# A change to a kernel

A Trainium2 kernel in Tile for eight cores. Each change is traced through the code before it is run; then its result is given, and at the end why.

## The inputs

From the reference program:

~~~python
kernel_name = 'mk_adj_resnorm_d1_adj_r2_9a4d7a'
_drawn_inputs = setup_float32
def setup_float32(seed: int=0):
    np.random.seed(seed)
    _w = jnp.asarray
    def _rec_inputs():
        import jax
        import jax.numpy as jnp
        _gk = jax.random.key(0)
        x = -0.0005207 + 1.001 * jax.random.normal(jax.random.fold_in(_gk, 1), (8, 1024, 64), jnp.float32)
        _a = jax.random.bernoulli(jax.random.fold_in(_gk, 2), 0.0078125, (1024, 1024))
        _a = jnp.logical_or(_a, jnp.swapaxes(_a, -1, -2))
        _a = jnp.logical_or(_a, jnp.eye(1024, dtype=bool))
        _af = _a.astype(jnp.float32)
        _af = _af * jax.random.uniform(jax.random.fold_in(_gk, 3), (1024, 1024), jnp.float32, 0.05, 1)
        adj = _af
        return (x, adj)
    x, adj = _rec_inputs()
    def _L0_gnn_setup():
        import jax, jax.numpy as jnp
        import numpy as np
        B, N, C_IN, C_OUT = (16, 1024, 64, 64)
        key = jax.random.key(0)
        ks = jax.random.split(key, 7)
        scale = 1.0 / np.sqrt(C_IN)
        return {'x': jax.random.normal(ks[0], (B, N, C_IN), dtype=jnp.float32), 'adj': jax.random.uniform(ks[1], (N, N), dtype=jnp.float32), 'Wq': jax.random.normal(ks[2], (C_OUT, C_IN), dtype=jnp.float32) * scale, 'bq': jax.random.normal(ks[3], (C_OUT,), dtype=jnp.float32) * scale, 'Wk': jax.random.normal(ks[4], (C_OUT, C_IN), dtype=jnp.float32) * scale, 'bk': jax.random.normal(ks[5], (C_OUT,), dtype=jnp.float32) * scale, 'Wv': jax.random.normal(ks[6], (C_OUT, C_IN), dtype=jnp.float32) * scale}
    _L0_gnn_all = _L0_gnn_setup()
    _L0_gnn_in = {k: v for k, v in _L0_gnn_all.items() if k in ('Wq', 'bq', 'Wk', 'bk', 'Wv')}
    del _L0_gnn_all
    return {'x': x, 'adj': adj, 'L0_gnn_Wq': _L0_gnn_in['Wq'], 'L0_gnn_bq': _L0_gnn_in['bq'], 'L0_gnn_Wk': _L0_gnn_in['Wk'], 'L0_gnn_bk': _L0_gnn_in['bk'], 'L0_gnn_Wv': _L0_gnn_in['Wv']}
def setup_float32(seed=0):
    import zlib
    import numpy as np
    out = dict(_drawn_inputs(seed))
    spreads = {}
    factors = {}
    for name, (base, spread) in spreads.items():
        noise = np.random.default_rng([zlib.crc32(name.encode()), seed]).standard_normal(out[name].shape)
        drawn = base * np.exp(spread * noise) if base else spread * noise
        out[name] = jnp.asarray(drawn.astype(out[name].dtype))
    for name, factor in factors.items():
        out[name] = (out[name] * factor).astype(out[name].dtype)
    return out
def setup_inputs():
    return {k: jnp.asarray(v).astype(jnp.bfloat16) for k, v in setup_float32(0).items()}
~~~

## The kernel

This version passes the check below.

~~~python
from concourse import bass, mybir
from concourse.replica_groups import get_dma_mask_from_physical, logical_to_physical_core_id
from concourse.libnrt import PhysicalAddress
BF = mybir.dt.bfloat16
F32 = mybir.dt.float32
ALU = mybir.AluOpType
ACT = mybir.ActivationFunctionType
AX = mybir.AxisListType
ENG = mybir.EngineType
def input_shard_spec():
    return {}
def route_to_rank0(arm):
    dst = logical_to_physical_core_id(arm.logical - arm.logical % 8)
    return PhysicalAddress.from_phys(dst), get_dma_mask_from_physical(arm.pa.phys, dst)
def batch_of(rank):
    return rank & 1 | (rank & 2) << 1 | (rank & 4) >> 1
def kernel(tc, ins, outs):
    nc = tc.nc
    LIMIT = 1e30
    VECTOR_SUMS = (0, 1, 4)
    out = outs[0]
    x, adj = ins["x"], ins["adj"]
    wq_d, wk_d, wv_d, bk_d = (ins["L0_gnn_" + n] for n in ("Wq", "Wk", "Wv", "bk"))
    groups = [list(range(8))]
    with (
        tc.sbuf_pool(name="sb", bufs=1) as sb,
        tc.psum_pool(name="ps_s", bufs=3) as ps_s,
        tc.psum_pool(name="ps_m", bufs=2) as ps_m,
    ):
        xb = sb.tile([128, 8, 64], BF, name="xb")
        adjr = sb.tile([128, 1024], BF, name="adjr")
        X = sb.tile([128, 8, 8, 64], BF, name="X")
        w = sb.tile([128, 3, 64], BF, name="w")
        bk = sb.tile([128, 1], BF, name="bk")
        nc.scalar.dma_start(out=w[0:64, 1], in_=wq_d[:, :])
        adj_v = adj.rearrange("(p r) k -> r p k", r=8)
        for arm in tc.SwitchCoreId([ENG.SP], n=128):
            rank = arm.logical % 8
            nc.sync.dma_start(out=xb[:], in_=x[batch_of(rank)].rearrange("(p t) c -> p t c", t=8))
            nc.sync.dma_start(out=w[0:64, 0], in_=wk_d[:, :])
            nc.sync.dma_start(out=bk[0:64], in_=bk_d[:].unsqueeze(1))
            nc.sync.dma_start(out=adjr[:], in_=adj_v[rank])
        for i in (0, 2, 1, 3):
            b = batch_of(2 * i)
            nc.sync.dma_start(out=X[:, 2 * i:2 * i + 2], in_=x.rearrange("b (p t) c -> p b t c", t=8)[:, b:b + 2])
        ident = sb.tile([128, 128], BF, name="ident")
        nc.gpsimd.memset(ident[:], 0.0)
        nc.gpsimd.affine_select(out=ident[:], in_=ident[:], compare_op=ALU.not_equal, fill=1.0,
                                base=0, pattern=[[-1, 128]], channel_multiplier=1)
        cen = sb.tile([64, 64], BF, name="cen")
        nc.gpsimd.memset(cen[:], -1.0 / 64)
        nc.gpsimd.affine_select(out=cen[:], in_=cen[:], compare_op=ALU.not_equal, fill=63.0 / 64,
                                base=0, pattern=[[-1, 64]], channel_multiplier=1)
        cen2 = sb.tile([128, 128], BF, name="cen2")
        nc.gpsimd.memset(cen2[:], 0.0)
        nc.gpsimd.memset(cen2[0:64, 0:64], -1.0 / 64)
        nc.gpsimd.memset(cen2[64:128, 64:128], -1.0 / 64)
        nc.gpsimd.affine_select(out=cen2[:], in_=cen2[:], compare_op=ALU.not_equal, fill=63.0 / 64,
                                base=0, pattern=[[-1, 128]], channel_multiplier=1)
        sq = [sb.tile([128, 4, 65], F32, name=f"sq{h}") for h in range(2)]
        for h in range(2):
            nc.gpsimd.memset(sq[h][:, :, 64], 1e-5)
        nc.gpsimd.dma_start(out=w[0:64, 2], in_=wv_d[:, :])
        wvc = sb.tile([128, 128], BF, name="wvc")
        nc.gpsimd.memset(wvc[:], 0.0)
        warm = sb.tile([128, 512], BF, name="warm")
        ones = sb.tile([128, 128], BF, name="ones")
        nc.gpsimd.memset(ones[:], 1.0)
        M = sb.tile([128, 128], BF, name="M")
        gb = sb.tile([128, 1], F32, name="gb")
        xT = sb.tile([128, 512], BF, name="xT")
        gT = sb.tile([128, 1024], BF, name="gT")
        aT = sb.tile([128, 8, 128], BF, name="aT")
        tsend = sb.tile([128, 8, 64], BF, name="tsend")
        tT = sb.tile([128, 2, 128], BF, name="tT")
        td = sb.tile([128, 4, 64], BF, name="td")
        flat = [sb.tile([128, 256], F32, name=f"flat{h}") for h in range(2)]
        eps = sb.tile([128, 1], F32, name="eps")
        nc.gpsimd.memset(eps[:], 1e-5)
        tlast = sb.tile([128, 64], F32, name="tlast")
        trecv = sb.tile([128, 8, 64], BF, name="trecv")
        P = sb.tile([128, 8, 1024], BF, name="P")
        nmax = sb.tile([128, 8], F32, name="nmax")
        rsum = sb.tile([128, 8], F32, name="rsum")
        rinv = sb.tile([128, 8], F32, name="rinv")
        ts = sb.tile([128, 8, 64], BF, name="ts")
        copy = sb.tile([128, 1024], BF, name="copy")
        junk = sb.tile([128, 1024], BF, name="junk")
        S = {}
        def scores(r):
            if r not in S:
                S[r] = ps_s.tile([128, 1024], F32, tag="S", name="S")
            at = 128 * (0, 1, 4, 5, 2, 3, 6, 7)[r]
            for h in range(2):
                rows = slice(64 * h, 64 * h + 64)
                nc.tensor.matmul(S[r][:, 512 * h:512 * h + 512], lhsT=gT[rows, at:at + 128], rhs=xT[rows, :],
                                 start=True, stop=True)
        def rowmax(r):
            nc.vector.tensor_reduce(nmax[:, r:r + 1], S[r][:, 0:128], axis=AX.X, op=ALU.max, negate=True)
        def exps(r):
            nc.scalar.activation(P[:, r], S[r][:], ACT.Exp, bias=nmax[:, r:r + 1],
                                 accum_out=None if r in VECTOR_SUMS else rsum[:, r:r + 1])
        def rowsum(r):
            nc.vector.tensor_scalar(out=junk[:], in0=P[:, r], scalar1=1.0, scalar2=0.0, op0=ALU.mult, op1=ALU.add,
                                    accum_out=rsum[:, r:r + 1])
        def scale(eng, r):
            eng.tensor_scalar(out=ts[:, r], in0=trecv[:, r], scalar1=rinv[:, r:r + 1], scalar2=None, op0=ALU.mult)
        def norm(eng, r0, r1):
            nc.vector.reciprocal(rinv[:, r0:r1], rsum[:, r0:r1])
            for r in range(r0, r1):
                scale(eng, r)
        def pv(r, last=3, lhs=ts, rhs=None):
            for h in range(2):
                nc.tensor.matmul(U[64 * h:64 * h + 64, :], lhsT=lhs[:, r], rhs=(P[:, r] if rhs is None else rhs)[:, 512 * h:512 * h + 512],
                                 start=r == 0, stop=r == last)
        with tc.manual_schedule(engines={ENG.PE, ENG.Activation, ENG.DVE}):
            nc.scalar.preload_act_table_set("natural_log_exp_and_others")
            nc.vector.memset(warm[:], 0.0)
            pz = ps_m.tile([128, 512], F32, tag="m", name="pz")
            def fill(dst, n, cols=512):
                for _ in range(n):
                    nc.tensor.matmul(dst[:, 0:cols], lhsT=warm[:, 0:128], rhs=warm[:, 0:cols], start=True, stop=True)
            fill(pz[:], 4)
            fill(pz[:], 1, 256)
            px = [ps_s.tile([128, 2, 512], BF, tag="S", name=f"px{i}") for i in range(2)]
            def transpose_x(i):
                for t in range(4):
                    half = slice(64 * (t // 2), 64 * (t // 2) + 64)
                    nc.tensor.transpose(px[i][half, 0, 128 * (t % 2):128 * (t % 2) + 128], xb[:, 4 * i + t], ident[:])
                nc.vector.tensor_copy(out=xT[:, 256 * i:256 * i + 256], in_=px[i][:, 0, 0:256])
            transpose_x(0)
            pm = ps_s.tile([128, 2, 512], F32, tag="S", name="pm")
            for h in range(2):
                half = slice(64 * h, 64 * h + 64)
                nc.tensor.matmul(pm[half, 0, 0:64], lhsT=w[0:64, 0], rhs=w[0:64, 1], start=True, stop=True)
            nc.scalar.copy(M[:].rearrange("p (a b) -> p a b", a=2), pm[:, 0, 0:64].unsqueeze(1).broadcast_to([128, 2, 64]))
            transpose_x(1)
            for h in range(2):
                half = slice(64 * h, 64 * h + 64)
                nc.tensor.matmul(pm[half, 1, 0:1], lhsT=w[0:64, 1], rhs=bk[0:64], start=True, stop=True)
            nc.scalar.copy(gb[:], pm[:, 1, 0:1])
            pg0 = ps_m.tile([128, 512], F32, tag="m", name="pg0")
            nc.tensor.matmul(pg0[:, 0:128], lhsT=M[0:64, :], rhs=xT[0:64, 0:128], start=True, stop=True)
            nc.vector.tensor_scalar(out=gT[:, 0:128], in0=pg0[:, 0:128], scalar1=gb[:], scalar2=None, op0=ALU.add)
            pg = [ps_s.tile([128, 512], F32, tag="S", name=f"pg{i + 1}") for i in range(2)]
            nc.tensor.matmul(pg[0][:, 0:384], lhsT=M[0:64, :], rhs=xT[0:64, 128:512], start=True, stop=True)
            nc.tensor.matmul(pg[1][:], lhsT=M[64:128, :], rhs=xT[64:128, :], start=True, stop=True)
            nc.vector.tensor_scalar(out=gT[:, 128:512], in0=pg[0][:, 0:384], scalar1=gb[:], scalar2=None, op0=ALU.add)
            nc.scalar.activation(gT[:, 512:1024], pg[1][:], ACT.Identity, bias=gb[:])
            nc.tensor.matmul(pg0[:, 128:256], lhsT=gT[0:64, 0:128], rhs=xT[0:64, 0:128], start=True, stop=True)
            nc.vector.tensor_reduce(nmax[:, 0:1], pg0[:, 128:256], axis=AX.X, op=ALU.max, negate=True)
            scores(0)
            ad = adjr[:].rearrange("p (q t) -> p t q", t=8)
            pa = []
            def transpose_adj(i):
                pa.append(ps_m.tile([128, 4, 128], BF, tag="m", name=f"pa{i}"))
                for t in range(4):
                    nc.tensor.transpose(pa[i][:, t], ad[:, 4 * i + t], ident[:])
            exps(0)
            scores(1)
            rowmax(1)
            scores(2)
            exps(1)
            transpose_adj(0)
            rowmax(2)
            rowsum(0)
            nc.vector.tensor_copy(out=aT[:, 0:4], in_=pa[0][:])
            transpose_adj(1)
            nc.vector.tensor_copy(out=aT[:, 4:8], in_=pa[1][:])
            pt = [ps_m.tile([128, 512], F32, tag="m", name=f"pt{i}") for i in range(2)]
            part = [slice(0, 6), slice(6, 8)]
            def tmat(i):
                for t in range(8):
                    nc.tensor.matmul(pt[i][:, 0:64 * (part[i].stop - part[i].start)], lhsT=aT[:, t], rhs=X[:, part[i], t, :],
                                     start=t == 0, stop=t == 7)
            def evacuate_t(i):
                nc.vector.tensor_copy(out=tsend[:, part[i]].rearrange("p r f -> p (r f)"),
                                      in_=pt[i][:, 0:64 * (part[i].stop - part[i].start)])
            scores(3)
            rowmax(3)
            exps(2)
            scores(4)
            rowsum(1)
            rowmax(4)
            exps(3)
            tmat(0)
            nc.vector.reciprocal(rinv[:, 0:1], rsum[:, 0:1])
            nc.vector.tensor_scalar(out=copy[:], in0=P[:, 0], scalar1=rinv[:, 0:1], scalar2=None, op0=ALU.mult)
            evacuate_t(0)
            scores(5)
            rowmax(5)
            tmat(1)
            evacuate_t(1)
            with tc.collective(replica_groups=groups, shared_outs=[trecv[:]], sems=1) as cc:
                inc = cc.remote_dma_broadcast_einops(trecv[:], tsend[:], remote_sem=cc.sems[0],
                                                     rearrange="R P S F -> S P R F")
                cc.wait_inc(cc.sems[0], inc, acquire=[trecv[:]])
            pw = ps_m.tile([128, 512], F32, tag="m", name="pw")
            for h in range(2):
                half = slice(64 * h, 64 * h + 64)
                nc.tensor.matmul(pw[half, 0:64], lhsT=w[0:64, 2], rhs=cen[:], start=True, stop=True)
            tt = ps_m.tile([128, 1024], BF, tag="m", name="tt")
            U = ps_m.tile([128, 512], F32, tag="m", name="U")
            tp = ps_m.tile([128, 4, 64], F32, tag="m", name="tp")
            halves = [slice(0, 64), slice(64, 128)]
            def residual(h):
                for c in range(2):
                    at = 128 * (2 * h + c)
                    for half in halves:
                        nc.tensor.matmul(po[h][half, c], lhsT=xT[:, at + half.start:at + half.stop], rhs=cen2[:],
                                         start=c == 0, stop=False, skip_group_check=True)
            for half in halves:
                nc.vector.tensor_copy(out=wvc[half, half], in_=pw[half, 0:64])
            scores(6)
            rowmax(6)
            exps(4)
            nc.vector.reciprocal(rinv[:, 1:4], rsum[:, 1:4])
            exps(5)
            scores(7)
            rowmax(7)
            exps(6)
            rowsum(4)
            po = [ps_s.tile([128, 2, 2, 64], F32, tag="S", name=f"po{h}") for h in range(2)]
            residual(0)
            for j in range(2):
                for i in range(2):
                    nc.tensor.transpose(tt[halves[i], 128 * j:128 * j + 128], trecv[:, 4 + 2 * j + i], ident[:])
            scale(nc.vector, 1)
            scale(nc.gpsimd, 2)
            scale(nc.vector, 3)
            nc.vector.tensor_copy(out=tT[:].rearrange("p j m -> p (j m)"), in_=tt[:, 0:256])
            pv(0, lhs=trecv, rhs=copy)
            pv(1)
            for j in range(2):
                for half in halves:
                    nc.tensor.matmul(tp[half, 2 * j:2 * j + 2].rearrange("p r f -> p (r f)"), lhsT=tT[:, j, half], rhs=wvc[:], start=True, stop=True)
            pv(2)
            pv(3)
            residual(1)
            exps(7)
            def direct(r, h):
                for c in range(2):
                    for l in range(2):
                        n = 512 * l + 128 * (2 * h + c)
                        nc.tensor.matmul(po[h][:, c, l], lhsT=P[:, r, n:n + 128], rhs=td[:, r - 4], start=False, stop=False, skip_group_check=True)
            def project(h):
                for c in range(2):
                    nc.tensor.matmul(po[h][:, c].rearrange("p l f -> p (l f)"), lhsT=uT[h][:, 128 * c:128 * c + 128], rhs=wvc[:],
                                     start=False, stop=False, skip_group_check=True)
            uT = [sb.tile([128, 256], BF, name=f"uT{h}") for h in range(2)]
            nc.vector.reciprocal(rinv[:, 4:7], rsum[:, 4:7])
            nc.vector.tensor_copy(out=tlast[:], in_=tp[:, 3])
            nc.vector.tensor_tensor(out=td[:, 0:3], in0=tp[:, 0:3], in1=rinv[:, 4:7].unsqueeze(2).broadcast_to([128, 3, 64]), op=ALU.mult)
            for r in range(4, 7):
                direct(r, 0)
            for h in range(2):
                nc.scalar.copy(uT[h][:], U[:, 256 * h:256 * h + 256])
            project(0)
            fine = sb.tile([128, 8], BF, name="fine")
            count = sb.tile([1, 1], mybir.dt.int32, name="count")
            safe = ps_s.tile([128, 1024], F32, tag="S", name="safe")
            nc.vector.reciprocal(rinv[:, 7:8], rsum[:, 7:8])
            nc.vector.tensor_scalar(out=fine[:], in0=rsum[:], scalar1=LIMIT, scalar2=None, op0=ALU.is_le)
            nc.vector.tensor_scalar(out=td[:, 3], in0=tlast[:], scalar1=rinv[:, 7:8], scalar2=None, op0=ALU.mult)
            direct(7, 0)
            nc.tensor.matmul(safe[:, 0:8], lhsT=ones[:], rhs=fine[:], start=True, stop=True)
            nc.vector.tensor_reduce(count[:], safe[0:1, 0:8], axis=AX.X, op=ALU.min)
            for r in range(4, 7):
                direct(r, 1)
            project(1)
            direct(7, 1)
            every = sb.tile([128, 2, 8, 256], BF, name="every")
            yo = [sb.tile([128, 256], BF, name=f"yo{h}") for h in range(2)]
            var = [sb.tile([128, 4], F32, name=f"var{h}") for h in range(2)]
            lnv = [sb.tile([128, 4], F32, name=f"lnv{h}") for h in range(2)]
            rstd = [sb.tile([128, 4], F32, name=f"rstd{h}") for h in range(2)]
            ov = out.rearrange("b (p h t) c -> h p b (t c)", h=2, t=4)
            with tc.collective(replica_groups=groups, shared_outs=[every[:]], sems=4) as cc:
                def squares(h):
                    return po[h][:].rearrange("p c l f -> p (c l) f")
                def square(h):
                    nc.scalar.activation(sq[h][:, :, 0:64], po[h][:].rearrange("p c l f -> p (c l) f"), ACT.Square, scale=0.125)
                    nc.vector.tensor_reduce(var[h][:], sq[h][:], axis=AX.X, op=ALU.add)
                def square_vector(h):
                    nc.scalar.activation(sq[h][:, 2:4, 0:64], po[h][:, 1], ACT.Square, scale=0.125)
                def square_scalar(h):
                    for l in range(2):
                        nc.scalar.activation(sq[h][:, l, 0:64], po[h][:, 0, l], ACT.Square, scale=0.125, accum_out=var[h][:, l:l + 1])
                    nc.scalar.activation(lnv[h][:, 0:2], var[h][:, 0:2], ACT.Ln, bias=eps[:])
                def reduce(h):
                    nc.vector.tensor_reduce(var[h][:, 2:4], sq[h][:, 2:4], axis=AX.X, op=ALU.add)
                    nc.scalar.activation(lnv[h][:, 2:4], var[h][:, 2:4], ACT.Ln)
                def rsqrt(h):
                    nc.scalar.activation(rstd[h][:], lnv[h][:], ACT.Exp, scale=-0.5)
                def output(eng, h, z):
                    eng.tensor_tensor(out=yo[h][:].rearrange("p (l c f) -> p c l f", l=2, c=2), in0=z,
                                      in1=rstd[h][:].rearrange("p (c l) -> p c l", c=2).unsqueeze(3).broadcast_to([128, 2, 2, 64]), op=ALU.mult)
                square_vector(0)
                square_scalar(0)
                reduce(0)
                square_vector(1)
                rsqrt(0)
                output(nc.vector, 0, po[0][:])
                square_scalar(1)
                reduce(1)
                rsqrt(1)
                output(nc.vector, 1, po[1][:])
                ok = nc.values_load(count[:], engines=[ENG.PE, ENG.Activation, ENG.Pool, ENG.DVE])
                with tc.If(ok < 128):
                    for r in range(8):
                        S[r] = safe
                        scores(r)
                        nc.vector.tensor_reduce(nmax[:, r:r + 1], safe[:], axis=AX.X, op=ALU.max, negate=True)
                        exps(r)
                        if r in VECTOR_SUMS:
                            rowsum(r)
                        norm(nc.vector, r, r + 1)
                        pv(r, last=7)
                    for h in range(2):
                        nc.scalar.copy(uT[h][:], U[:, 256 * h:256 * h + 256])
                        residual(h)
                        project(h)
                        square(h)
                        nc.scalar.activation(lnv[h][:], var[h][:], ACT.Ln)
                        rsqrt(h)
                        nc.vector.tensor_copy(out=flat[h][:], in_=po[h][:].rearrange("p c l f -> p (c l f)"))
                        output(nc.gpsimd, h, flat[h][:].rearrange("p (c l f) -> p c l f", c=2, l=2))
                for arm in tc.SwitchCoreId([ENG.Pool, ENG.SP], n=128):
                    rank = arm.logical % 8
                    if not rank:
                        cc.wait_entry_barrier(synchronizes=[every[:]])
                    if rank:
                        pa0, mask = route_to_rank0(arm)
                        b = batch_of(rank)
                        for h in range(2):
                            cc.remote_dma(every[:, h, b], yo[h][:], remote_sem=cc.sems[b // 4 * 2 + h],
                                          pid=pa0.pnc, routing_id=pa0.rid, dma_engine_mask=mask)
                    else:
                        n_inc = [0, 0]
                        for s in range(1, 8):
                            a = logical_to_physical_core_id(arm.logical + s)
                            n_inc[batch_of(s) // 4] += get_dma_mask_from_physical(a, arm.pa.phys).bit_count()
                        for h in range(2):
                            (nc.gpsimd if h else nc.sync).dma_start(out=ov[h][:, 0], in_=yo[h][:])
                            for k in range(2):
                                slots = slice(4 * k + (k == 0), 4 * k + 4)
                                cc.wait_inc(cc.sems[2 * k + h], n_inc[k], acquire=[every[:, h, slots]])
                                nc.sync.dma_start(out=ov[h][:, slots], in_=every[:, h, slots])
~~~

## The check

Each version is built for the chip and then run in the instruction-level simulator with its race detector on. The run must end, and the outputs must be finite and agree with the reference within bounds. A version can fail by a data race, a semaphore race, a deadlock, NaN or inf, wrong values, a read of memory that it has not written, or a refusal by the build. The simulator fills memory that was never written with NaN and refuses most reads of bytes that still belong to an earlier tile. Tile gives a tile its slot at its first write; tiles of one tag take their slots in the order in which the code first writes them, while other ready work may be reordered; a deadlock over slots is found when the kernel is built.

## Change 1, to the kernel above

~~~diff
--- before.py
+++ after.py
@@ -57,9 +57,7 @@
         nc.gpsimd.memset(cen2[64:128, 64:128], -1.0 / 64)
         nc.gpsimd.affine_select(out=cen2[:], in_=cen2[:], compare_op=ALU.not_equal, fill=63.0 / 64,
                                 base=0, pattern=[[-1, 128]], channel_multiplier=1)
-        sq = [sb.tile([128, 4, 65], F32, name=f"sq{h}") for h in range(2)]
-        for h in range(2):
-            nc.gpsimd.memset(sq[h][:, :, 64], 1e-5)
+        sq = [sb.tile([128, 4, 64], F32, name=f"sq{h}") for h in range(2)]
         nc.gpsimd.dma_start(out=w[0:64, 2], in_=wv_d[:, :])
         wvc = sb.tile([128, 128], BF, name="wvc")
         nc.gpsimd.memset(wvc[:], 0.0)
@@ -207,8 +205,8 @@
                 for c in range(2):
                     at = 128 * (2 * h + c)
                     for half in halves:
-                        nc.tensor.matmul(po[h][half, c], lhsT=xT[:, at + half.start:at + half.stop], rhs=cen2[:],
-                                         start=c == 0, stop=False, skip_group_check=True)
+                        nc.tensor.matmul(po[h][half, c, 0:128], lhsT=xT[:, at + half.start:at + half.stop], rhs=cen2[:],
+                                         start=True, stop=False, skip_group_check=True)
             for half in halves:
                 nc.vector.tensor_copy(out=wvc[half, half], in_=pw[half, 0:64])
             scores(6)
@@ -220,7 +218,7 @@
             rowmax(7)
             exps(6)
             rowsum(4)
-            po = [ps_s.tile([128, 2, 2, 64], F32, tag="S", name=f"po{h}") for h in range(2)]
+            po = [ps_s.tile([128, 2, 512], F32, tag="S", name=f"po{h}") for h in range(2)]
             residual(0)
             for j in range(2):
                 for i in range(2):
@@ -242,10 +240,10 @@
                 for c in range(2):
                     for l in range(2):
                         n = 512 * l + 128 * (2 * h + c)
-                        nc.tensor.matmul(po[h][:, c, l], lhsT=P[:, r, n:n + 128], rhs=td[:, r - 4], start=False, stop=False, skip_group_check=True)
+                        nc.tensor.matmul(po[h][:, c, 64 * l:64 * l + 64], lhsT=P[:, r, n:n + 128], rhs=td[:, r - 4], start=False, stop=False, skip_group_check=True)
             def project(h):
                 for c in range(2):
-                    nc.tensor.matmul(po[h][:, c].rearrange("p l f -> p (l f)"), lhsT=uT[h][:, 128 * c:128 * c + 128], rhs=wvc[:],
+                    nc.tensor.matmul(po[h][:, c, 0:128], lhsT=uT[h][:, 128 * c:128 * c + 128], rhs=wvc[:],
                                      start=False, stop=False, skip_group_check=True)
             uT = [sb.tile([128, 256], BF, name=f"uT{h}") for h in range(2)]
             nc.vector.reciprocal(rinv[:, 4:7], rsum[:, 4:7])
@@ -271,40 +269,40 @@
             direct(7, 1)
             every = sb.tile([128, 2, 8, 256], BF, name="every")
             yo = [sb.tile([128, 256], BF, name=f"yo{h}") for h in range(2)]
+            z = [sb.tile([128, 128], F32, name=f"z{h}") for h in range(2)]
             var = [sb.tile([128, 4], F32, name=f"var{h}") for h in range(2)]
             lnv = [sb.tile([128, 4], F32, name=f"lnv{h}") for h in range(2)]
             rstd = [sb.tile([128, 4], F32, name=f"rstd{h}") for h in range(2)]
             ov = out.rearrange("b (p h t) c -> h p b (t c)", h=2, t=4)
             with tc.collective(replica_groups=groups, shared_outs=[every[:]], sems=4) as cc:
-                def squares(h):
-                    return po[h][:].rearrange("p c l f -> p (c l) f")
-                def square(h):
-                    nc.scalar.activation(sq[h][:, :, 0:64], po[h][:].rearrange("p c l f -> p (c l) f"), ACT.Square, scale=0.125)
-                    nc.vector.tensor_reduce(var[h][:], sq[h][:], axis=AX.X, op=ALU.add)
+                def block(h):
+                    return po[h][:, :, 0:128].rearrange("p c (l f) -> p c l f", l=2)
                 def square_vector(h):
-                    nc.scalar.activation(sq[h][:, 2:4, 0:64], po[h][:, 1], ACT.Square, scale=0.125)
+                    nc.vector.tensor_copy(out=z[h][:], in_=po[h][:, 1, 0:128])
+                    for l in range(2):
+                        zl = z[h][:, 64 * l:64 * l + 64]
+                        nc.vector.scalar_tensor_tensor(out=sq[h][:, 2 + l], in0=zl, scalar=1.0 / 64, in1=zl, op0=ALU.mult, op1=ALU.mult,
+                                                       accum_out=var[h][:, 2 + l:3 + l])
                 def square_scalar(h):
                     for l in range(2):
-                        nc.scalar.activation(sq[h][:, l, 0:64], po[h][:, 0, l], ACT.Square, scale=0.125, accum_out=var[h][:, l:l + 1])
-                    nc.scalar.activation(lnv[h][:, 0:2], var[h][:, 0:2], ACT.Ln, bias=eps[:])
-                def reduce(h):
-                    nc.vector.tensor_reduce(var[h][:, 2:4], sq[h][:, 2:4], axis=AX.X, op=ALU.add)
-                    nc.scalar.activation(lnv[h][:, 2:4], var[h][:, 2:4], ACT.Ln)
+                        nc.scalar.activation(sq[h][:, l], block(h)[:, 0, l], ACT.Square, scale=0.125, accum_out=var[h][:, l:l + 1])
+                def log(h):
+                    nc.scalar.activation(lnv[h][:], var[h][:], ACT.Ln, bias=eps[:])
                 def rsqrt(h):
                     nc.scalar.activation(rstd[h][:], lnv[h][:], ACT.Exp, scale=-0.5)
                 def output(eng, h, z):
                     eng.tensor_tensor(out=yo[h][:].rearrange("p (l c f) -> p c l f", l=2, c=2), in0=z,
                                       in1=rstd[h][:].rearrange("p (c l) -> p c l", c=2).unsqueeze(3).broadcast_to([128, 2, 2, 64]), op=ALU.mult)
+                square_scalar(0)
                 square_vector(0)
-                square_scalar(0)
-                reduce(0)
+                log(0)
+                rsqrt(0)
+                square_scalar(1)
                 square_vector(1)
-                rsqrt(0)
-                output(nc.vector, 0, po[0][:])
-                square_scalar(1)
-                reduce(1)
+                output(nc.vector, 0, block(0))
+                log(1)
                 rsqrt(1)
-                output(nc.vector, 1, po[1][:])
+                output(nc.vector, 1, block(1))
                 ok = nc.values_load(count[:], engines=[ENG.PE, ENG.Activation, ENG.Pool, ENG.DVE])
                 with tc.If(ok < 128):
                     for r in range(8):
@@ -320,10 +318,11 @@
                         nc.scalar.copy(uT[h][:], U[:, 256 * h:256 * h + 256])
                         residual(h)
                         project(h)
-                        square(h)
-                        nc.scalar.activation(lnv[h][:], var[h][:], ACT.Ln)
+                        square_scalar(h)
+                        square_vector(h)
+                        log(h)
                         rsqrt(h)
-                        nc.vector.tensor_copy(out=flat[h][:], in_=po[h][:].rearrange("p c l f -> p (c l f)"))
+                        nc.vector.tensor_copy(out=flat[h][:].rearrange("p (c n) -> p c n", c=2), in_=po[h][:, :, 0:128])
                         output(nc.gpsimd, h, flat[h][:].rearrange("p (c l f) -> p c l f", c=2, l=2))
                 for arm in tc.SwitchCoreId([ENG.Pool, ENG.SP], n=128):
                     rank = arm.logical % 8
~~~

### Trace

1. Hunks in order.
 - `sq` shrinks from `[128, 4, 65]` to `[128, 4, 64]`, and the memset of 1e-5 into column 64 goes.
 - `residual` writes `po[h][half, c, 0:128]`, with `start=True` for both values of `c`.
 - `po` becomes `[128, 2, 512]` F32 under tag "S".
 - `direct` and `project` index `po` by bank and column.
 - New SBUF tiles `z[h]`, `[128, 128]` F32. `squares`, `square` and `reduce` go; `block`, `log` and a vector-engine `square_vector` come.
 - The tail call order is rewritten.
 - The fallback inside `tc.If` uses the new helpers and a reshaped `flat` copy.

2. PSUM size. `po[h]` takes 2*512*4 = 4096 bytes per partition, two banks. The slot of tag "S" was already 4096 bytes, since `S` is `[128, 1024]` F32. Three such slots make 6 banks and the two one-bank slots of `ps_m` make 8. Nothing grows.

3. Slot order under "S". First writes still run S5, S6, S7, po0 in `residual(0)`, po1 in `residual(1)`, then `safe`. po0 needs S5 released, whose readers `rowmax(5)` and `exps(5)` precede it. po1 needs S6, read last by `exps(6)`. `safe` needs S7, read last by `exps(7)`, which is issued before the `safe` matmul. None of those readers waits on po, so there is no cycle.

4. Could `start=True` on `c = 1` erase the sums of `c = 0`? The PSUM page of the Trainium skill states that a starting matmul clears written bits over its whole 2 KiB bank on the quadrants it writes. `c = 0` starts at byte 0 and `c = 1` at byte 2048, so the banks differ. Within a bank, half 0:64 covers quadrants 0 and 1, and half 64:128 covers quadrants 2 and 3. No clear hits another's bits. The old flag `c == 0` would have left bank 1 with stale bits; the new one begins both banks properly.

5. Accumulation. `residual(0)` sets the bits of columns 0..127 in both banks on all four quadrants. `direct(4, 0)` with c=0, l=0 reads `P[:, 4, 0:128]` and adds into columns 0..63; with c=1, l=1, n = 512 + 128 = 640, it adds into columns 64..127 of bank 1. `direct(6, 0)` is alike, `project(0)` adds a 128-column product per bank, and `direct(7, 0)` ends it. For h=1, c=1, l=1, n = 512 + 384 = 896 and the slice ends at 1024. Every column read later lies in 0..127, all written. Columns 128..511 are never read: `block` slices `0:128`, `square_vector` slices `0:128`, and so does the `flat` copy.

6. Matmul shapes. In `residual` the lhsT has 64 columns, giving 64 output partitions, and `cen2` gives 128 columns, matching `[64, 128]`. All use K=128, so two row tiles never share a bank.

7. Does `block(h)` have the right order? `po[h][:, :, 0:128]` split as `(l f)` gives p, c, l, f with steps 512, 64, 1. That matches the `p c l f` view of `yo`, and `rstd` viewed as `(c l)`: columns 0,1 are c=0 and columns 2,3 are c=1. `square_scalar` fills `var` 0 and 1 from bank 0; `square_vector` fills 2 and 3 from bank 1. Consistent.

8. Operands of the new vector instructions. The copy takes one PSUM input of 128 F32 and writes `z`. `scalar_tensor_tensor` then has both inputs in SBUF, the same slice `zl` starting at partition 0, so the rule on two SBUF inputs in different quadrants and the limit of one PSUM input are both met. Output `sq[h][:, 2 + l]` is `[128, 64]` F32. Its accumulator output is `[128, 1]` F32. The same-engine read of `z` after the copy needs a wait, and that is a tracked access of an ordinary tile.

9. What does the accumulator compute here? In `rowsum` the existing `tensor_scalar` uses `op1=ALU.add` with its accumulator, while this instruction has `op1=ALU.mult`. If the accumulation followed `op1`, the result would be a product of 64 squares and `rstd` would be badly wrong. If it sums, the result is sum(z*z)/64, which is what `scale=0.125` squared gives on the scalar engine. For `tensor_scalar` the second slot may double as the reduction, but here `op1` must combine with the tensor `in1`, so it is not free to name the reduction. The Trainium skill does not say which operator this form reduces with; a sum is the natural reading, and this remains the open risk.

10. Epsilon. The removed memset supplied 64's-column 1e-5 for `var` 2:4, and the old `Ln` on those had no bias. Now `log` applies `bias=eps[:]` to all four columns, and `eps` is set by `nc.gpsimd.memset(eps[:], 1e-5)`. The fallback too uses `log`, so epsilon appears once everywhere. No remaining line reads column 64 of `sq`.

11. Names. `square(h)`, `reduce(h)` and `squares` have no remaining callers. The parameter `z` of `output` hides the list only inside that function, and `square_vector` reads the list. `log` is local.

12. Order at the tail. Scalar engine: squares 0, `log(0)`, `rsqrt(0)`, squares 1, `log(1)`, `rsqrt(1)`. Vector engine: `square_vector(0)`, `square_vector(1)`, `output` 0, `output` 1. `log(0)` waits for `square_vector(0)`, which waits only for matmuls; `output` 0 waits for `rsqrt(0)`; `log(1)` waits for `square_vector(1)`, which precedes `output` 0 on its queue. All edges point forward, so no deadlock.

13. Bank conflicts. While the scalar engine reads bank 0 of `po[0]`, the vector engine reads bank 1. `output` 0 reads both banks of `po[0]`, but follows `rsqrt(0)`, hence the scalar squares by data. Meanwhile the scalar engine is on `po[1]`, another slot. TensorE writing `po[1]` in `direct(7, 1)` touches neither bank of `po[0]`. Every cross-engine pair on one bank is ordered.

14. Writes to `var[h]` from two engines go to disjoint columns, and `log` reads all four after both writers.

15. Fallback. `residual(h)` restarts both banks, `project` adds, both squares run, and the `flat` copy maps `[128, 2, 128]` onto 256 contiguous elements in c, l, f order, as the following view expects. The copy and `square_scalar` both read bank 0 from two engines within one tensor, a pair that the tile framework serializes by bank.

16. SBUF grows by two 512-byte tiles less 32 bytes of `sq`, small.

17. Weighing. The addressing, flags, slots, epsilon and ordering all close. The riskiest new access is the accumulator of `scalar_tensor_tensor` into `var[h][:, 2 + l:3 + l]`; it closes if it sums, since `1.0 / 64` then matches 0.125 squared. A failure there would show as wrong values. The forecast is that the version passes.

Verdict before the run: it passes the check (chance of passing: 86 in 100).

### Result

The version passed the check.

## Why change 1 passed

A near version read memory that it had not written, or went out of bounds:

~~~text
concourse.bass_interp.WorkerFailure: Worker process crashed during simulation: 1 (exit code 1), 2 (exit code 1), 3 (exit code 1), 4 (exit code 1), 5 (exit code 1), 6 (exit code 1), 7 (exit code 1), 8 (exit code 1)
Worker 1 raised RuntimeError: Attempt to read data for psum tensor po0_801 (id: 24) accessed memory that's potentially conflicting with
- S_762 (line 90, id: 17)
(The other workers' errors are in this exception's `raised`, and on stderr.)
~~~

From that version to this one:

~~~diff
--- before.py
+++ after.py
@@ -207,5 +207,5 @@
                     for half in halves:
                         nc.tensor.matmul(po[h][half, c, 0:128], lhsT=xT[:, at + half.start:at + half.stop], rhs=cen2[:],
-                                         start=c == 0, stop=False, skip_group_check=True)
+                                         start=True, stop=False, skip_group_check=True)
             for half in halves:
                 nc.vector.tensor_copy(out=wvc[half, half], in_=pw[half, 0:64])
~~~

The weakest point is the new layout of `po`. In the passing kernel `po[h]` was `[128, 2, 2, 64]` F32, 1024 bytes, so both values of `c` lay in one 2 KiB bank. There `start=c == 0` sufficed: the `c = 0` matmul cleared that bank's bits on its quadrants, and the `c = 1` matmul found them clear and overwrote.

With `[128, 2, 512]` each `c` has its own bank. The rule that decides, from the PSUM page of the Trainium skill, is that a starting matmul clears bits only in its own bank, on the quadrants it writes; without the flag a matmul adds where a bit is set. The slot was last filled by `scores`, whose 512-column matmuls set the bits of both banks.

In the near version bank 1 never got a start. Its message names a read of `po0_801` that conflicts with `S_762`, an earlier tile of the same tag. It does not name the reading instruction; but the two versions differ only in the flag of the `c = 1` matmuls of `residual`, and the tensor is `po0`, so it is the `c = 1` matmul of `residual(0)`, which accumulates onto old scores. The sole differing line, `start=True`, makes that matmul overwrite. The two row halves cover different quadrants, so neither start clears the other's bits, and `direct` and `project` then add to columns 0..127 only.

On a chip. No chip run of this version is shown, and a pass in the simulator leaves that open.

The trace in hindsight. The forecast was right. Step 4 decided it: "The old flag `c == 0` would have left bank 1 with stale bits" is what the near version's run bears out. Step 5 completes it, with `n` recounted as 640 and 896. Step 9 rested on a guess about which operator the accumulator of `scalar_tensor_tensor` reduces with; the passing run settles, for the simulator, that it sums. Step 15 leaned on the framework's serialization by bank; the fallback arm is not shown to have run.

To carry over. When an accumulator in PSUM is spread from one bank over several, check that each bank × quadrant gets its own starting matmul, since a flag tied to the first index of a shared bank no longer covers the others.
